# A change to a kernel

A Trainium2 kernel in Tile. Each change is traced through the code before it is run; then its result is given, and at the end why.

## The inputs

From the reference program:

~~~python
kernel_name = 'mk_adaln_ffn_d2_seqx_r2_0e5e32'
~~~

The reference program's inputs, by name, type and shape:

~~~text
x: float32 [32, 128, 1024]
itok_B_1_198: int32 [32]
itok_B_0_6: int32 [32]
L0_cond_weights: float32 [200, 128, 128]
L0_ffn_gate_w: float32 [64, 1024]
L0_ffn_wg: float32 [64, 1024, 384]
L0_ffn_wu: float32 [64, 1024, 384]
L0_ffn_wd: float32 [64, 384, 1024]
L1_cond_W: float32 [1024, 1024]
L1_cond_A: float32 [8, 16, 1024]
L1_cond_Bm: float32 [8, 1024, 16]
L1_cond_scalings: float32 [8]
L1_ffn_base_w: float32 [1024, 1024]
L1_ffn_base_b: float32 [1024]
L1_ffn_router_w: float32 [8, 1024]
L1_ffn_router_b: float32 [8]
L1_ffn_lora_A: float32 [8, 1024, 16]
L1_ffn_lora_B: float32 [8, 16, 1024]
~~~

## The kernel

This version passes the check below. Parts that the changes do not touch are left out, as marked.

~~~python
from contextlib import ExitStack
import concourse.bass as bass
import concourse.tile as tile
from concourse import mybir
from concourse.masks import make_identity
from concourse._compat import with_exitstack
F32 = mybir.dt.float32
I32 = mybir.dt.int32
U32 = mybir.dt.uint32
AF = mybir.ActivationFunctionType
ALU = mybir.AluOpType
AX = mybir.AxisListType
PSUM = bass.MemoryType.PSUM
DRAM = bass.MemoryType.DRAM
P = 128
NB = 32
NT = NB * P
H = 1024
HC = H // P
E = 64
K = 8
I = 384
IC = I // P
CAP = 256
NJ = CAP // P
LOW = -3.0e38
LORA_SCALING = 2.0
E2 = 8
R = 16
GB = 4
NX = E2 * R + E2
NO = H + NX
BLOCKS = [(0, 388), (388, 776), (776, NO)]
PIECES = [(0, 126), (126, 320), (320, 512)]
BW = 388
NS = BLOCKS[1][1]
NA = NX + R
HH = HC // 2
KC = HC + 2
NQP = NB // 2
Q = 32
NQ = P // Q
W4 = H // NQ
@with_exitstack
def kernel_body(
    ctx: ExitStack,
    tc: tile.TileContext,
    x: bass.AP,
    cond: bass.AP,
    adapter: bass.AP,
    cond_w: bass.AP,
    x_t: bass.AP,
    gate_w: bass.AP,
    wg: bass.AP,
    wu: bass.AP,
    wd: bass.AP,
    WB: bass.AP,
    AT: bass.AP,
    scal: bass.AP,
    head_w: bass.AP,
    base_b: bass.AP,
    router_b: bass.AP,
    lora_B: bass.AP,
    out: bass.AP,
):
    nc = tc.nc
    dram = ctx.enter_context(tc.tile_pool(name="dram", bufs=1, space=DRAM))
    const = ctx.enter_context(tc.tile_pool(name="const", bufs=1))
    comb = ctx.enter_context(tc.tile_pool(name="comb", bufs=1))
    hbuf = dram.tile([NT + P, H], F32, name="hbuf")
    ybuf = dram.tile([NT + P, H], F32, name="ybuf")
    ranks = dram.tile([E, NB + 1, 2, P], F32, name="ranks")
    cwbuf = dram.tile([P, HC, NS], F32, name="cwbuf")
    ident = const.tile([P, P], F32, name="ident")
    make_identity(nc, ident)
    ones = const.tile([P, P], F32, name="ones")
    nc.gpsimd.memset(ones, 1.0)
    tri = const.tile([P, P], F32, name="tri")
    nc.gpsimd.affine_select(
        tri, ones, pattern=[[1, P]], compare_op=ALU.is_ge, fill=0.0, base=0, channel_multiplier=-1
    )
    pcol = const.tile([P, 1], F32, name="pcol")
    nc.gpsimd.iota(
        pcol, pattern=[[0, 1]], base=0, channel_multiplier=1, allow_small_or_imprecise_dtypes=True
    )
    iota_t = const.tile([P, P], F32, name="iota_t")
    nc.gpsimd.iota(
        iota_t, pattern=[[1, P]], base=0, channel_multiplier=0, allow_small_or_imprecise_dtypes=True
    )
    row0 = const.tile([P, E], F32, name="row0")
    nc.gpsimd.iota(
        row0,
        pattern=[[NB + 1, E]],
        base=0,
        channel_multiplier=0,
        allow_small_or_imprecise_dtypes=True,
    )
    slotc = const.tile([P, NJ], F32, name="slotc")
    nc.gpsimd.iota(
        slotc,
        pattern=[[P, NJ]],
        base=0,
        channel_multiplier=1,
        allow_small_or_imprecise_dtypes=True,
    )
    quad = const.tile([P, 1], F32, name="quad")
    over = const.tile([P, NQ - 1], F32, name="over")
    for q in range(1, NQ):
        nc.vector.tensor_scalar(over[:, q - 1 : q], pcol, float(q * Q), None, ALU.is_ge)
    nc.vector.tensor_reduce(quad, over, AX.X, ALU.add)
    inquad = const.tile([P, 1], F32, name="inquad")
    nc.vector.tensor_scalar(inquad, quad, -float(Q), pcol, ALU.mult, ALU.add)
    qmask = const.tile([P, NQ], F32, name="qmask")
    nc.vector.tensor_scalar(qmask, iota_t[:, 0:NQ], quad, None, ALU.is_equal)
    spread = const.tile([P, P], F32, name="spread")
    nc.gpsimd.iota(
        spread,
        pattern=[[0, NQ], [1, Q]],
        base=0,
        channel_multiplier=0,
        allow_small_or_imprecise_dtypes=True,
    )
    nc.vector.tensor_scalar(spread, spread, inquad, None, ALU.is_equal)
    cond_i = const.tile([P, NB], I32, name="cond_i")
    nc.sync.dma_start(cond_i, cond.to_broadcast([P, NB]))
    cond_rows = const.tile([P, NB], I32, name="cond_rows")
    nc.vector.tensor_scalar(cond_rows, cond_i, float(P), pcol, ALU.mult, ALU.add)
    adapter_i = const.tile([P, NB], I32, name="adapter_i")
    scal_bc = const.tile([P, E2], F32, name="scal_bc")
    adapter_rows = const.tile([P, NB], I32, name="adapter_rows")
    adapter_f = const.tile([P, NB], F32, name="adapter_f")
    smask = const.tile([P, NB, E2], F32, name="smask")
    own = const.tile([P, HC], F32, name="own")
    far = const.tile([P, 1], F32, name="far")
    rb_bc = const.tile([P, E2], F32, name="rb_bc")
    G_sb = comb.tile([P, NO], F32, name="G_sb")
    wpool = ctx.enter_context(ExitStack())
    wts = wpool.enter_context(tc.tile_pool(name="wts", bufs=2, side="right"))
    fpool = ctx.enter_context(ExitStack())
    fs = fpool.enter_context(tc.tile_pool(name="fs", bufs=1))
    pf = fpool.enter_context(tc.tile_pool(name="pf", bufs=1, space=PSUM))
    slot_tok = fs.tile([P, E * NJ], I32, name="slot_tok")
    slot_w = fs.tile([P, E * NJ], F32, name="slot_w")
    slot_row = fs.tile([P, E * NJ * NQ], I32, name="slot_row")
    upto = fs.tile([P, E, NB], F32, name="upto")
    def head_block(n):
        lo, hi = BLOCKS[n]
        hw = wts.tile([P, HC * BW], F32, name=f"hw_{n}", tag="wg")
        hw = hw[:, 0 : HC * (hi - lo)].rearrange("p (j o) -> p j o", j=HC)
        sync.dma_start(hw, head_w[:, lo:hi].rearrange("(j p) o -> p j o", p=P))
        return hw
    def left_block(u, k, tag):
        wb = wts.tile([P, 3, HC, P], F32, name=f"WB_{u}_{k}", tag=tag)
        sync.dma_start(wb, WB[:, 3 * k : 3 * k + 3, :, :])
        return [wb[:, d, :, :] for d in range(3)]
    def multiplied(n, d, hw, left, pool, tag, pe):
        w = BLOCKS[n][1] - BLOCKS[n][0]
        pcw = pool.tile([P, 512], F32, name=f"pcw_{n}_{d}", tag=tag)[:, 0:w]
        for j in range(HC):
            if j == HC // 2:
                yield
            pe.matmul(pcw, left[d][:, j, :], hw[:, j, :], start=(j == 0), stop=(j == HC - 1))
        yield pcw
    def kept(ins):
        tc.keep_in_program_order(ins)
        return ins
    class InOrder:
        def __init__(self, engine):
            self.engine = engine
        def __getattr__(self, name):
            op = getattr(self.engine, name)
            return lambda *args, **kw: kept(op(*args, **kw))
# ... lines 173 to 175 left out
    def looked_up(es):
        n = len(es)
        u = es[0]
        some = upto[:, u : u + n, :]
        batch = fs.tile([P, n, NJ], F32, name=f"batch_{u}", tag="batch", bufs=3)
        rank = fs.tile([P, n, NJ], F32, name=f"rank_{u}", tag="rank", bufs=3)
        for j in range(NJ):
            past = fs.tile([P, n, NB], F32, name=f"past_{u}_{j}", tag="past")
            dve.tensor_scalar(past, some, slotc[:, j : j + 1], None, ALU.is_le)
            dve.tensor_reduce(batch[:, :, j], past, AX.X, ALU.add)
            dve.tensor_tensor(past, past, some, ALU.mult)
            dve.tensor_reduce(rank[:, :, j], past, AX.X, ALU.max)
            dve.tensor_scalar(
                rank[:, :, j], rank[:, :, j], -1.0, slotc[:, j : j + 1], ALU.mult, ALU.add
            )
        row = fs.tile([P, n, NJ], I32, name=f"row_{u}", tag="row", bufs=3)
        dve.tensor_tensor(
            row, batch, row0[:, u : u + n].unsqueeze(2).to_broadcast([P, n, NJ]), ALU.add
        )
        return {"u": u, "n": n, "batch": batch, "rank": rank, "row": row, "rk": None, "got": 0}
    def fetched(some, count):
        if some["rk"] is None:
            some["rk"] = fs.tile(
                [P, some["n"] * NJ, 2, P], F32, name=f"rkg_{some['u']}", tag="rkg", bufs=2
            )
        for s in range(some["got"], some["got"] + count):
            kept(
                nc.gpsimd.indirect_dma_start(
                    out=some["rk"][:, s, :, :].rearrange("p i t -> p (i t)"),
                    out_offset=None,
                    in_=ranks.rearrange("e b i t -> (e b) (i t)"),
                    in_offset=bass.IndirectOffsetOnAxis(
                        ap=some["row"][:, s // NJ, s % NJ : s % NJ + 1], axis=0
                    ),
                )
            )
        some["got"] += count
    def found(some, lo, hi):
        u = some["u"] + lo
        n = (hi - lo) * NJ
        flat = some["batch"][:, lo:hi, :].rearrange("p e j -> p (e j)")
        rank = some["rank"][:, lo:hi, :].rearrange("p e j -> p (e j)")
        rk = some["rk"][:, lo * NJ : hi * NJ, :, :]
        hit = fs.tile([P, n, P], F32, name=f"hit_{u}", tag="hit")
        place = fs.tile([P, n], F32, name=f"place_{u}", tag="place")
        dve.tensor_tensor(
            hit, rk[:, :, 0, :], rank.unsqueeze(2).to_broadcast([P, n, P]), ALU.is_le
        )
        dve.tensor_reduce(place, hit, AX.X, ALU.add)
        dve.tensor_tensor(
            hit,
            iota_t.unsqueeze(1).to_broadcast([P, n, P]),
            place.unsqueeze(2).to_broadcast([P, n, P]),
            ALU.is_equal,
        )
        dve.tensor_tensor(hit, hit, rk[:, :, 1, :], ALU.mult)
        mine = slice(u * NJ, u * NJ + n)
        dve.tensor_reduce(slot_w[:, mine], hit, AX.X, ALU.add)
        empty = fs.tile([P, n], F32, name=f"empty_{u}", tag="empty")
        dve.tensor_scalar(empty, flat, float(NB), pcol, ALU.is_equal, ALU.mult)
        dve.tensor_tensor(place, place, empty, ALU.add)
        tok = fs.tile([P, n], F32, name=f"tok_{u}", tag="tok")
        dve.scalar_tensor_tensor(tok, flat, float(P), place, ALU.mult, ALU.add)
        byq = fs.tile([P, n, NQ], F32, name=f"byq_{u}", tag="byq")
        dve.tensor_tensor(
            byq,
            tok.unsqueeze(2).to_broadcast([P, n, NQ]),
            qmask.unsqueeze(1).to_broadcast([P, n, NQ]),
            ALU.mult,
        )
        dve.tensor_copy(slot_tok[:, mine], tok)
        prow = pf.tile([P, 512], F32, name=f"prow_{u}", tag="prow")[:, 0 : n * NQ]
        pe.matmul(
            prow, spread, byq.rearrange("p s q -> p (s q)"), start=True, stop=True
        )
        some["prow"] = (slice(u * NJ * NQ, (u * NJ + n) * NQ), prow)
    def placed(some):
        rows, prow = some["prow"]
        dve.tensor_scalar(slot_row[:, rows], prow, float(NQ), quad, ALU.mult, ALU.add)
    quarters = hbuf.rearrange("n (a w) -> (n a) w", a=NQ)
    def gathered(e):
        halves = []
        for j in range(NJ):
            xin = fs.tile([P, NQ, W4], F32, name=f"xin_{e}_{j}", tag="xin", bufs=4)
            for q in range(NQ):
                s = (e * NJ + j) * NQ + q
                kept(
                    nc.gpsimd.indirect_dma_start(
                        out=xin[:, q, :],
                        out_offset=None,
                        in_=quarters,
                        in_offset=bass.IndirectOffsetOnAxis(
                            ap=slot_row[:, s : s + 1], axis=0
                        ),
                    )
                )
            halves.append(xin)
        return halves
    with (
        tc.tile_pool(name="a1", bufs=1) as a1,
        tc.tile_pool(name="a6", bufs=6) as a6,
        tc.tile_pool(name="a2", bufs=2) as a2,
        tc.tile_pool(name="pa_big", bufs=4, space=PSUM) as pa_big,
        tc.tile_pool(name="pa_sm", bufs=3, space=PSUM) as pa_sm,
    ):
        xs, xTs, ws = {}, {}, {}
        def loaded_turned(b):
            xTs[b] = a6.tile([P, HC, P], F32, name=f"xTb_{b}", tag="xTb", bufs=4)
            sync.dma_start(xTs[b].rearrange("p j c -> p (j c)"), x_t[b])
        def loaded_batch(b):
            ws[b] = a6.tile([P, P], F32, name=f"w_{b}", tag="w_b")
            pool.indirect_dma_start(
                out=ws[b],
                out_offset=None,
                in_=cond_w,
                in_offset=bass.IndirectOffsetOnAxis(ap=cond_rows[:, b : b + 1], axis=0),
            )
            xs[b] = a6.tile([P, H], F32, name=f"x_{b}", tag="x_t")
            sync.dma_start(xs[b], x[b])
        def scored(g):
            pxg = pa_sm.tile([P, GB, E], F32, name=f"pxg_{g}", tag="sm")
            for t in range(GB):
                xT_b = xTs.pop(g * GB + t)
                for j in range(HC):
                    pe.matmul(
                        pxg[:, t, :],
                        xT_b[:, j, :],
                        gw_sb[:, j, :],
                        start=(j == 0),
                        stop=(j == HC - 1),
                    )
            xg = a2.tile([P, GB, E], F32, name=f"xg_{g}", tag="xg")
            dve.tensor_copy(xg, pxg)
            for b in range((g + 1) * GB, min((g + 2) * GB, NB)):
                loaded_turned(b)
            return xg
        def mixed(b):
            rows = slice(b * P, (b + 1) * P)
            h_sb = a2.tile([P, H], F32, name=f"h_{b}", tag="h_sb", bufs=3)
            for n in range(2):
                cols = slice(n * 512, (n + 1) * 512)
                ph = pa_big.tile([P, 512], F32, name=f"ph_{b}_{n}", tag="big")
                pe.matmul(ph, ws[b], xs[b][:, cols], start=True, stop=True)
                if n == 0:
                    act.copy(h_sb[:, cols], ph)
                else:
                    dve.tensor_copy(h_sb[:, cols], ph)
            act.dma_start(hbuf[rows, :], h_sb)
        def carried(b):
            sync.dma_start(ybuf[b * P : (b + 1) * P, :], x[b])
        def logits(g, xg):
            plog = pa_sm.tile([P, GB, E], F32, name=f"plog_{g}", tag="sm")
            for t in range(GB):
                pe.matmul(plog[:, t, :], ws[g * GB + t], xg[:, t, :], start=True, stop=True)
            top = a2.tile([P, GB, K], F32, name=f"top_{g}", tag="top")
            left = a2.tile([P, GB, E], F32, name=f"left_{g}", tag="left")
            for t in range(GB):
                dve.max(top[:, t, :], plog[:, t, :])
                dve.match_replace(left[:, t, :], top[:, t, :], plog[:, t, :], LOW)
            nmax = a2.tile([P, GB], F32, name=f"nmax_{g}", tag="nmax")
            dve.tensor_scalar(nmax, top[:, :, 0], -1.0, None, ALU.mult)
            ex = a2.tile([P, GB, E], F32, name=f"ex_{g}", tag="ex")
            for t in range(GB):
                act.activation(ex[:, t, :], plog[:, t, :], AF.Exp, bias=nmax[:, t : t + 1])
            mask = a2.tile([P, GB, E], F32, name=f"mask_{g}", tag="mask")
            dve.tensor_scalar(mask, left, LOW, None, ALU.is_equal)
            return ex, mask
        def weights_of(g, ex, mask):
            wt = a2.tile([P, GB, E], F32, name=f"wt_{g}", tag="wt")
            dve.tensor_tensor(wt, ex, mask, ALU.mult)
            wsum = a2.tile([P, GB], F32, name=f"wsum_{g}", tag="wsum")
            dve.tensor_reduce(wsum, wt, AX.X, ALU.add)
            rsum = a2.tile([P, GB], F32, name=f"rsum_{g}", tag="rsum")
            dve.reciprocal(rsum, wsum)
            dve.tensor_tensor(wt, wt, rsum.unsqueeze(2).to_broadcast([P, GB, E]), ALU.mult)
            return wt
        def counted(g, mask, wt):
            rk_sb = a2.tile([E, GB, 2, P], F32, name=f"rk_{g}", tag="rk", bufs=1)
            for i in range(2):
                prk = pa_sm.tile([E, 2, 2, P], F32, name=f"prk_{g}_{i}", tag="sm")
                for t in range(2):
                    pe.matmul(prk[:, t, 0, :], mask[:, 2 * i + t, :], tri, start=True, stop=True)
                    pe.matmul(prk[:, t, 1, :], wt[:, 2 * i + t, :], ident, start=True, stop=True)
                act.copy(rk_sb[:, 2 * i : 2 * i + 2, :, :], prk)
            act.dma_start(ranks[:, g * GB : (g + 1) * GB, :, :], rk_sb)
            pcnt = pa_sm.tile([P, GB, E], F32, name=f"pcnt_{g}", tag="sm")
            pe.matmul(pcnt, ones, mask, start=True, stop=True)
            for t in range(GB):
                b = g * GB + t
                if b == 0:
                    dve.tensor_copy(upto[:, :, b], pcnt[:, t, :])
                else:
                    dve.tensor_tensor(upto[:, :, b], upto[:, :, b - 1], pcnt[:, t, :], ALU.add)
        def combined(n, d):
            lo, hi = BLOCKS[n]
            halves = multiplied(n, d, hws[n], lefts, pa_big, "big", pe)
            next(halves)
            yield
            pcw = next(halves)
            if d < HC:
                cw = fs.tile([P, BW], F32, name=f"cw_{n}_{d}", tag="cw", bufs=3)[:, 0 : hi - lo]
                act.copy(cw, pcw)
                act.dma_start(cwbuf[:, d, lo:hi], cw)
            else:
                act.copy(G_sb[:, lo:hi], pcw)
            yield
        gw_sb = a1.tile([P, HC, E], F32, name="gw_sb")
        loaded_turned(0)
        sync.dma_start(gw_sb.rearrange("p j e -> p (j e)"), gate_w)
        for b in range(1, GB):
            loaded_turned(b)
        for b in range(6):
            loaded_batch(b)
        zeros = a1.tile([P, 256], F32, name="zeros")
        dve.memset(zeros, 0.0)
        pad = a1.tile([E, 2, P], F32, name="pad")
        dve.memset(pad[:, 0, :], float(NT))
        dve.memset(pad[:, 1, :], 0.0)
        NG = NB // GB
        rest = [(0, d) for d in range(HC + 1)]
        xg = scored(0)
        hws = {0: head_block(0)}
        lefts = left_block("a", 0, "wd")
        for g in range(NG):
            ex, mask = logits(g, xg)
            for t in range(GB):
                b = g * GB + t
                mixed(b)
                if t == 1:
                    wt = weights_of(g, ex, mask)
                if b + 6 < NB:
                    loaded_batch(b + 6)
                if b >= 8:
                    carried(b - 8)
            if g == NG - 2:
                for buf in (hbuf, ybuf):
                    act.dma_start(
                        buf[NT : NT + P, :].rearrange("p (n c) -> p n c", c=256),
                        zeros.unsqueeze(1).to_broadcast([P, H // 256, 256]),
                    )
                act.dma_start(ranks[:, NB, :, :], pad)
            for _ in range((0, 1, 1, 1, 1, 1, 2, 2)[g]):
                for _ in combined(*rest.pop(0)):
                    pass
            if g + 1 < NG:
                xg = scored(g + 1)
                if g == 0:
                    lefts += left_block("a", 1, "wd")
                    lefts += left_block("a", 2, "wu")
                if g == 4:
                    hws[1] = head_block(1)
            counted(g, mask, wt)
        part = {0: looked_up([0, 1, 2, 3])}
        fetched(part[0], 4 * NJ)
        for b in range(NB - 8, NB):
            carried(b)
        gathers = {}
        for d in range(HC + 1):
            step = combined(1, d)
            next(step)
            if d == 2:
                found(part[0], 0, 1)
                placed(part[0])
                gathers[0] = gathered(0)
            elif d == 3:
                found(part[0], 1, 2)
                placed(part[0])
                gathers[1] = gathered(1)
            elif d == 4:
                found(part[0], 2, 4)
                part[1] = looked_up([4, 5, 6, 7])
                fetched(part[1], 4 * NJ)
            next(step)
    nc.sync.dma_start(adapter_i, adapter.to_broadcast([P, NB]))
    nc.sync.dma_start(scal_bc, scal.to_broadcast([P, E2]))
    dve.tensor_scalar(adapter_rows, adapter_i, float(P), pcol, ALU.mult, ALU.add)
    dve.tensor_copy(adapter_f, adapter_i)
    dve.tensor_tensor(
        smask,
        adapter_f.unsqueeze(2).to_broadcast([P, NB, E2]),
        iota_t[:, 0:E2].unsqueeze(1).to_broadcast([P, NB, E2]),
        ALU.is_equal,
    )
    dve.tensor_tensor(
        smask, smask, scal_bc.unsqueeze(1).to_broadcast([P, NB, E2]), ALU.mult
    )
    dve.tensor_scalar(own, iota_t[:, 0:HC], float(Q), inquad, ALU.mult, ALU.add)
    dve.tensor_scalar(far, quad, float(W4), None, ALU.mult)
    dve.tensor_scalar(own, own, far, None, ALU.add)
    nc.sync.dma_start(rb_bc, router_b.to_broadcast([P, E2]))
    with (
        tc.tile_pool(name="b1", bufs=1, reuse_waits="tile") as b1,
        tc.tile_pool(name="b2", bufs=2, reuse_waits="tile") as b2,
        tc.tile_pool(name="b3", bufs=3, reuse_waits="tile") as b3,
        tc.tile_pool(name="pb_s", bufs=4, space=PSUM, reuse_waits="tile") as pb_s,
        tc.tile_pool(name="pb_o", bufs=2, space=PSUM, reuse_waits="tile") as pb_o,
    ):
        def columns(e, halves):
            xT = b2.tile([P, HC, CAP], F32, name=f"xT_{e}", tag="xT")
            for j in range(NJ):
                dve.transpose(
                    xT[:, :, j * P : (j + 1) * P].rearrange("p j (q r) -> p q j r", r=Q),
                    halves[j].rearrange("p q (j c) -> p q j c", c=Q),
                )
            return xT
        def loaded(e):
            wg_sb = wts.tile([P, HC * BW], F32, name=f"wg_{e}", tag="wg")
            nc.sync.dma_start(wg_sb[:, 0 : HC * I], wg[e])
            wg_sb = wg_sb[:, 0 : HC * I].rearrange("p (j i) -> p j i", j=HC)
            wu_sb = wts.tile([P, HC, I], F32, name=f"wu_{e}", tag="wu")
            nc.sync.dma_start(wu_sb.rearrange("p j i -> p (j i)"), wu[e])
            wd_sb = wts.tile([P, IC, H], F32, name=f"wd_{e}", tag="wd")
            nc.sync.dma_start(wd_sb.rearrange("p i h -> p (i h)"), wd[e])
            return wg_sb, wu_sb, wd_sb
        def weight_sums(e, wg_sb, wu_sb, right):
            b11, b21 = wg_sb[:, 0:HH, :], wg_sb[:, HH:HC, :]
            b12, b22 = wu_sb[:, 0:HH, :], wu_sb[:, HH:HC, :]
            t1, t2, t4 = (
                b1.tile([P, HH, I], F32, name=f"t{k}_{e}", tag=f"t{k}") for k in (1, 2, 4)
            )
            right.update({1: b11, 2: b21, 3: b22, 4: t4, 5: t1, 6: t2, 7: b12})
            yield dve.tensor_tensor(t1, b12, b11, ALU.subtract)
            yield dve.tensor_tensor(b12, b22, b12, ALU.subtract)
            yield dve.tensor_tensor(t2, b22, t1, ALU.subtract)
            yield dve.tensor_tensor(t4, b21, t2, ALU.subtract)
        def token_sums(e, xT, left):
            a11, a12 = xT[:, 0:HH, 0:P], xT[:, HH:HC, 0:P]
            a21, a22 = xT[:, 0:HH, P:CAP], xT[:, HH:HC, P:CAP]
            s1, s2, s4 = (
                b1.tile([P, HH, P], F32, name=f"s{k}_{e}", tag=f"s{k}") for k in (1, 2, 4)
            )
            left.update({1: a11, 2: a12, 3: s4, 4: a22, 5: s1, 6: s2, 7: a21})
            yield dve.tensor_tensor(s1, a21, a22, ALU.add)
            yield dve.tensor_tensor(a21, a11, a21, ALU.subtract)
            yield dve.tensor_tensor(s2, s1, a11, ALU.subtract)
            yield dve.tensor_tensor(s4, a12, s2, ALU.subtract)
        def product(e, k, left, right):
            bank = pb_s.tile([P, 512], F32, name=f"pp_{e}_{k}", tag="pp")[:, 0:I]
            for j in range(HH):
                nc.tensor.matmul(
                    bank, left[k][:, j, :], right[k][:, j, :], start=(j == 0), stop=(j == HH - 1)
                )
            return bank
        def added(e, name, one, other):
            out = b1.tile([P, I], F32, name=f"{name}_{e}", tag=name)
            dve.tensor_tensor(out, one, other, ALU.add)
            return out
        def first_product(e, left, right):
            p1 = b1.tile([P, I], F32, name=f"p1_{e}", tag="p1", bufs=2)
            nc.scalar.copy(p1, product(e, 1, left, right))
            return p1
        def sigmoid(e, name, gate):
            h = b1.tile([P, I], F32, name=f"{name}_{e}", tag=name)
            nc.scalar.activation(h, gate, AF.Sigmoid)
            return h
        def gated(e, p1, left, right, tokens, weights):
            u2 = added(e, "u2", p1, product(e, 6, left, right))
            p5 = product(e, 5, left, right)
# ... lines 534 to 556 left out
        def turned(e, j, h):
            pt = pb_o.tile([P, 4, P], F32, name=f"pth_{e}_{j}", tag="pth", bufs=1)
            for i in range(IC):
                nc.tensor.transpose(pt[:, i, :], h[:, i * P : (i + 1) * P], ident)
            hT = b2.tile([P, IC, P], F32, name=f"hTb_{e}_{j}", tag="hTb")
            nc.scalar.copy(hT, pt[:, 0:IC, :])
            return hT
        fetch, find, place, look = {}, {0: 1}, {1: 1}, {}
# ... lines 565 to 571 left out
        left, right = {}, {}
        for _ in weight_sums(0, *mine[:2], right):
            pass
        xT = columns(0, gathers[0])
        for _ in token_sums(0, xT, left):
# ... lines 577 to 579 left out
        for e in range(E):
# ... lines 581 to 597 left out
            for j in range(NJ):
                s = e * NJ + j
                o_sb = b3.tile([P, H], F32, name=f"o_{e}_{j}", tag="o_sb")
                for n in range(2):
                    cols = slice(n * 512, (n + 1) * 512)
                    po = pb_o.tile([P, 512], F32, name=f"po_{e}_{j}_{n}", tag="po")
# ... lines 604 to 631 left out
    c1 = ctx.enter_context(tc.tile_pool(name="c1", bufs=1, reuse_waits="tile"))
    c2 = ctx.enter_context(tc.tile_pool(name="c2", bufs=2, reuse_waits="tile"))
    pc_p = ctx.enter_context(tc.tile_pool(name="pc_p", bufs=4, space=PSUM, reuse_waits="tile"))
    pc_x = ctx.enter_context(tc.tile_pool(name="pc_x", bufs=1, space=PSUM, reuse_waits="tile"))
    pc_t = ctx.enter_context(tc.tile_pool(name="pc_t", bufs=2, space=PSUM, reuse_waits="tile"))
    BM = c1.tile([P, KC, 2, 512], F32, name="BM")
    pxw = [c1.tile([P, HC, NA], F32, name=f"pxw_{i}") for i in range(2)]
    chan = c1.tile([P, 2, 512], F32, name="chan")
    nc.gpsimd.iota(
        chan.rearrange("p n c -> p (n c)"),
        pattern=[[1, H]],
        base=0,
        channel_multiplier=0,
        allow_small_or_imprecise_dtypes=True,
    )
    t1, t2, t4 = (c1.tile([P, KC // 2, 512], F32, name=f"ts{k}") for k in (1, 2, 4))
    def rows_of(k):
        return BM.rearrange("p (c k) n w -> p k c n w", k=2)[:, k]
    def map_sums(lo, hi):
        b11, b12 = rows_of(0)[:, :, 0, lo:hi], rows_of(0)[:, :, 1, lo:hi]
        b21, b22 = rows_of(1)[:, :, 0, lo:hi], rows_of(1)[:, :, 1, lo:hi]
        dve.tensor_tensor(t1[:, :, lo:hi], b12, b11, ALU.subtract)
        dve.tensor_tensor(t2[:, :, lo:hi], b22, t1[:, :, lo:hi], ALU.subtract)
        dve.tensor_tensor(b12, b22, b12, ALU.subtract)
        dve.tensor_tensor(t4[:, :, lo:hi], b21, t2[:, :, lo:hi], ALU.subtract)
# ... lines 657 to 665 left out
    def with_ones(d, lo, hi, src):
        dve.scalar_tensor_tensor(
            BM[:, d, :, lo:hi], chan[:, :, lo:hi], own[:, d : d + 1], src, ALU.is_equal, ALU.add
        )
    def loaded_x1(q, side):
        rows = ybuf[q * 2 * P : (q + 1) * 2 * P, :]
        xq = side.tile([P, 2 * NQ, W4], F32, name=f"xq_{q}", tag="xq", bufs=1)
        for a in range(NQ):
            nc.sync.dma_start(
                xq[a * Q : (a + 1) * Q, :, :],
                rows[:, a * W4 : (a + 1) * W4].rearrange("(q r) w -> r q w", r=Q),
            )
        return xq
    def own_maps(q):
        ab = c2.tile([P, 2, HC * R], F32, name=f"ab_{q}", tag="ab")
        for t in range(2):
            b = 2 * q + t
            pool.indirect_dma_start(
                out=ab[:, t, :],
                out_offset=None,
                in_=AT,
                in_offset=bass.IndirectOffsetOnAxis(ap=adapter_rows[:, b : b + 1], axis=0),
            )
        return ab
    def turned_x1(q, xq, side):
        X = side.tile([P, KC, 2 * P], F32, name=f"X_{q}", tag="X", bufs=1)
        for t in range(2):
            dve.transpose(
                X[:, 0:HC, t * P : (t + 1) * P].rearrange("p j (q r) -> p q j r", r=Q),
                xq[:, t * NQ : (t + 1) * NQ, :].rearrange("p q (j c) -> p q j c", c=Q),
            )
        return X
    def inner(q, X, ab):
        px = pc_x.tile([P, 2, NA], F32, name=f"px_{q}", tag="px")
# ... lines 700 to 711 left out
        pxs = c2.tile([P, 2, NX], F32, name=f"pxs_{q}", tag="pxs")
        act.copy(pxs, px[:, :, 0:NX])
        xm = c2.tile([P, 2, E2, R], F32, name=f"xm_{q}", tag="xm")
# ... lines 715 to 721 left out
    def turned_in(q, X, chunk, m):
        pt = pc_t.tile([P, 2, P], F32, name=f"pt_{q}_{chunk}", tag="pt")
        for t in range(2):
            pe.transpose(pt[:, t, :], m[:, t].rearrange("p e r -> p (e r)"), ident)
        act.copy(X[:, chunk, :], pt.rearrange("p t c -> p (t c)"))
    def corrected(q, X, pxs):
        pg = pc_x.tile([P, 2, NX], F32, name=f"pg_{q}", tag="pg")
        for t in range(2):
            pe.matmul(
                pg[:, t, :],
                X[:, HC + 1, t * P : (t + 1) * P],
                G_sb[:, 0:NX],
                start=True,
                stop=True,
            )
        return pg
    def routed(q, pxs, pg):
        dve.tensor_tensor(pxs, pxs, pg, ALU.add)
        lg = c2.tile([P, 2, E2], F32, name=f"lg_{q}", tag="lg")
# ... lines 741 to 743 left out
        nmax = c2.tile([P, 2], F32, name=f"nmaxc_{q}", tag="nmaxc")
        dve.tensor_reduce(nmax, lg, AX.X, ALU.max, negate=True)
        ex = c2.tile([P, 2, E2], F32, name=f"exc_{q}", tag="exc")
        top = c2.tile([P, 2, 8], F32, name=f"topc_{q}", tag="topc")
        idx = c2.tile([P, 2, 8], U32, name=f"idxc_{q}", tag="idxc")
# ... lines 749 to 753 left out
        idxf = c2.tile([P, 2, 2], F32, name=f"idxfc_{q}", tag="idxfc")
        dve.tensor_copy(idxf, idx[:, :, 0:2])
        tsum = c2.tile([P, 2], F32, name=f"tsumc_{q}", tag="tsumc")
        dve.tensor_reduce(tsum, top[:, :, 0:2], AX.X, ALU.add)
        rtop = c2.tile([P, 2], F32, name=f"rtopc_{q}", tag="rtopc")
        dve.reciprocal(rtop, tsum)
        gv = c2.tile([P, 2, 2], F32, name=f"gv_{q}", tag="gv")
# ... lines 761 to 768 left out
        pick = c2.tile([P, 2, 2, E2], F32, name=f"pick_{q}", tag="pick")
# ... lines 770 to 779 left out
        gate = c2.tile([P, 2, E2], F32, name=f"gate_{q}", tag="gate")
        dve.tensor_tensor(gate, pick[:, :, 0, :], pick[:, :, 1, :], ALU.add)
        mid = c2.tile([P, 2, E2, R], F32, name=f"mid_{q}", tag="mid")
# ... lines 783 to 789 left out
    def token_sums2(q, X):
        A = X.rearrange("p (c k) t -> p k c t", k=2)
        a11, a12 = A[:, 0, :, 0:P], A[:, 1, :, 0:P]
        a21, a22 = A[:, 0, :, P : 2 * P], A[:, 1, :, P : 2 * P]
        s1, s2, s4 = (
            c1.tile([P, KC // 2, P], F32, name=f"ss{k}_{q}", tag=f"ss{k}") for k in (1, 2, 4)
        )
        dve.tensor_tensor(s1, a21, a22, ALU.add)
        dve.tensor_tensor(s2, s1, a11, ALU.subtract)
        dve.tensor_tensor(a21, a11, a21, ALU.subtract)
        dve.tensor_tensor(s4, a12, s2, ALU.subtract)
        return {1: a11, 2: a12, 3: s4, 4: a22, 5: s1, 6: s2, 7: a21}
    hw = head_block(2)
    lefts = left_block("b", 0, "wu") + left_block("b", 1, "wd")
# ... lines 804 to 823 left out
    for d in range(HC + 1):
        _, pcw = multiplied(2, d, hw, lefts, pc_p, "pp", pe)
# ... lines 826 to 834 left out
        elif d == 3:
            X = turned_x1(0, xq, c1)
# ... lines 837 to 846 left out
    left = token_sums2(0, X)
    wpool.close()
    c3 = ctx.enter_context(tc.tile_pool(name="c3", bufs=1, side="right", reuse_waits="tile"))
    bias = c3.tile([P, 2, 512], F32, name="bias")
# ... lines 851 to 853 left out
    for q in range(NQP):
# ... lines 855 to 857 left out
        def product2(k):
            bank = pc_p.tile([P, 512], F32, name=f"pr_{u}_{k}", tag="pp")
            for c in range(KC // 2):
                pe.matmul(
                    bank, left[k][:, c, :], right[k][:, c, :], start=(c == 0), stop=(c == KC // 2 - 1)
                )
            return bank
        def summed(name, one, other, out=None):
            if out is None:
                out = c3.tile([P, 512], F32, name=f"{name}_{u}", tag=name)
            dve.tensor_tensor(out, one, other, ALU.add)
            return out
        o = [c3.tile([P, H], F32, name=f"out{t}_{u}", tag=f"out{t}", bufs=2) for t in range(2)]
        rows = [slice((2 * q + t) * P, (2 * q + t + 1) * P) for t in range(2)]
        if more:
            X = turned_x1(q + 1, xq, side)
# ... lines 874 to 890 left out
        summed("c12", u4, product2(3), o[0][:, 512:H])
        nc.sync.dma_start(out[rows[0], :], o[0])
        if more:
            turned_in(q + 1, X, HC, mid)
        p4 = product2(4)
        if more:
            left = token_sums2(q + 1, X)
        summed("c21", u3, p4, o[1][:, 0:512])
        nc.sync.dma_start(out[rows[1], :], o[1])
def kernel(
    x,
    itok_B_1_198,
    itok_B_0_6,
    L0_cond_weights,
    L0_ffn_gate_w,
    L0_ffn_wg,
    L0_ffn_wu,
# ... lines 908 to 918 left out
):
# ... lines 920 to 922 left out
    a = np.asarray
    base = a(L1_ffn_base_w).T
    head = np.concatenate(
        [a(L1_ffn_lora_A).transpose(1, 0, 2).reshape(H, E2 * R), a(L1_ffn_router_w).T]
        + [base[:, n * 512 + lo : n * 512 + hi] for lo, hi in PIECES for n in range(2)],
        axis=1,
    )
    def by_quarter(v):
        return v.reshape(NQ, HC, Q, -1).transpose(0, 2, 1, 3).reshape(P, HC, -1)
    lefts = np.concatenate(
        [
            a(L1_cond_W).reshape(HC, P, NQ, HC, Q).transpose(1, 3, 0, 2, 4).reshape(P, HC, HC, P),
            a(L1_cond_Bm).transpose(1, 0, 2).reshape(HC, P, 1, P).transpose(1, 2, 0, 3),
        ],
        axis=1,
    )
    ins = {
        "x": a(x),
        "cond": a(itok_B_1_198).reshape(1, NB),
        "adapter": a(itok_B_0_6).reshape(1, NB),
        "cond_w": a(L0_cond_weights).reshape(-1, P),
        "x_t": a(x).reshape(NB, P, HC, P).transpose(0, 3, 2, 1).reshape(NB, P, H),
        "gate_w": a(L0_ffn_gate_w).reshape(E, HC, P).transpose(2, 1, 0).reshape(P, -1),
        "wg": np.stack([by_quarter(v) for v in a(L0_ffn_wg)]).reshape(E, P, -1),
        "wu": np.stack([by_quarter(v) for v in a(L0_ffn_wu)]).reshape(E, P, -1),
        "wd": a(L0_ffn_wd).reshape(E, IC, P, H).transpose(0, 2, 1, 3).reshape(E, P, -1),
        "WB": lefts,
        "AT": np.stack([by_quarter(v.T) for v in a(L1_cond_A)]).reshape(E2 * P, -1),
        "scal": a(L1_cond_scalings).reshape(1, -1),
        "head_w": head,
        "base_b": a(L1_ffn_base_b).reshape(1, H),
        "router_b": a(L1_ffn_router_b).reshape(1, E2),
        "lora_B": a(L1_ffn_lora_B).reshape(-1, H),
    }
    nc = bacc.Bacc("TRN2", target_bir_lowering=False, num_devices=1)
    arrays, args = {}, []
    for name, v in ins.items():
        v = np.ascontiguousarray(v)
        arrays[f"in_{name}"] = v
        args.append(
            nc.dram_tensor(
# ... lines 964 to 966 left out
    args.append(nc.dram_tensor("out_y", (NT, H), F32, kind="ExternalOutput").ap())
    with tile.TileContext(nc) as tc:
        kernel_body(tc, *args)
    r = run_bass_kernel_spmd(nc, [arrays], core_ids=[0])
    return r.results[0]["out_y"].reshape(NB, P, H)
~~~

## The check

Each version is built for the chip and then run in the instruction-level simulator with its race detector on. The run must end, and the outputs must be finite and agree with the reference within bounds. A version can fail by a data race, a semaphore race, a deadlock, NaN or inf, wrong values, a read of memory that it has not written, or a refusal by the build. The simulator fills memory that was never written with NaN and refuses most reads of bytes that still belong to an earlier tile. Tile gives a tile its slot at its first write; tiles of one tag take their slots in the order in which the code first writes them, while other ready work may be reordered; a deadlock over slots is found when the kernel is built.

## Change 1, to the kernel above

~~~diff
--- before.py
+++ after.py
@@ -49,7 +49,7 @@
     cond: bass.AP,
     adapter: bass.AP,
     cond_w: bass.AP,
-    x_t: bass.AP,
+    x_q: bass.AP,
     gate_w: bass.AP,
     wg: bass.AP,
     wu: bass.AP,
@@ -75,10 +75,6 @@
     make_identity(nc, ident)
     ones = const.tile([P, P], F32, name="ones")
     nc.gpsimd.memset(ones, 1.0)
-    tri = const.tile([P, P], F32, name="tri")
-    nc.gpsimd.affine_select(
-        tri, ones, pattern=[[1, P]], compare_op=ALU.is_ge, fill=0.0, base=0, channel_multiplier=-1
-    )
     pcol = const.tile([P, 1], F32, name="pcol")
     nc.gpsimd.iota(
         pcol, pattern=[[0, 1]], base=0, channel_multiplier=1, allow_small_or_imprecise_dtypes=True
@@ -110,6 +106,14 @@
     nc.vector.tensor_reduce(quad, over, AX.X, ALU.add)
     inquad = const.tile([P, 1], F32, name="inquad")
     nc.vector.tensor_scalar(inquad, quad, -float(Q), pcol, ALU.mult, ALU.add)
+    mytok = const.tile([P, 1], F32, name="mytok")
+    nc.vector.tensor_scalar(mytok, inquad, float(NQ), quad, ALU.mult, ALU.add)
+    upon = const.tile([P, P], F32, name="upon")
+    nc.vector.tensor_scalar(upon, iota_t, mytok, None, ALU.is_ge)
+    order = const.tile([P, P], F32, name="order")
+    nc.vector.tensor_scalar(order, iota_t, mytok, None, ALU.is_equal)
+    qrow = const.tile([P, 1], F32, name="qrow")
+    nc.vector.tensor_scalar(qrow, quad, float(P), None, ALU.mult)
     qmask = const.tile([P, NQ], F32, name="qmask")
     nc.vector.tensor_scalar(qmask, iota_t[:, 0:NQ], quad, None, ALU.is_equal)
     spread = const.tile([P, P], F32, name="spread")
@@ -236,10 +240,12 @@
         dve.tensor_tensor(place, place, empty, ALU.add)
         tok = fs.tile([P, n], F32, name=f"tok_{u}", tag="tok")
         dve.scalar_tensor_tensor(tok, flat, float(P), place, ALU.mult, ALU.add)
+        quarter = fs.tile([P, n], F32, name=f"quarter_{u}", tag="quarter")
+        dve.scalar_tensor_tensor(quarter, flat, float(NQ * P), place, ALU.mult, ALU.add)
         byq = fs.tile([P, n, NQ], F32, name=f"byq_{u}", tag="byq")
         dve.tensor_tensor(
             byq,
-            tok.unsqueeze(2).to_broadcast([P, n, NQ]),
+            quarter.unsqueeze(2).to_broadcast([P, n, NQ]),
             qmask.unsqueeze(1).to_broadcast([P, n, NQ]),
             ALU.mult,
         )
@@ -251,7 +257,7 @@
         some["prow"] = (slice(u * NJ * NQ, (u * NJ + n) * NQ), prow)
     def placed(some):
         rows, prow = some["prow"]
-        dve.tensor_scalar(slot_row[:, rows], prow, float(NQ), quad, ALU.mult, ALU.add)
+        dve.tensor_scalar(slot_row[:, rows], prow, qrow, None, ALU.add)
     quarters = hbuf.rearrange("n (a w) -> (n a) w", a=NQ)
     def gathered(e):
         halves = []
@@ -278,10 +284,7 @@
         tc.tile_pool(name="pa_big", bufs=4, space=PSUM) as pa_big,
         tc.tile_pool(name="pa_sm", bufs=3, space=PSUM) as pa_sm,
     ):
-        xs, xTs, ws = {}, {}, {}
-        def loaded_turned(b):
-            xTs[b] = a6.tile([P, HC, P], F32, name=f"xTb_{b}", tag="xTb", bufs=4)
-            sync.dma_start(xTs[b].rearrange("p j c -> p (j c)"), x_t[b])
+        xs, ws, hTs, hqs, plogs, tops, lefts_of, exs, masks, wts_of = ({} for _ in range(10))
         def loaded_batch(b):
             ws[b] = a6.tile([P, P], F32, name=f"w_{b}", tag="w_b")
             pool.indirect_dma_start(
@@ -290,74 +293,73 @@
                 in_=cond_w,
                 in_offset=bass.IndirectOffsetOnAxis(ap=cond_rows[:, b : b + 1], axis=0),
             )
-            xs[b] = a6.tile([P, H], F32, name=f"x_{b}", tag="x_t")
-            sync.dma_start(xs[b], x[b])
-        def scored(g):
-            pxg = pa_sm.tile([P, GB, E], F32, name=f"pxg_{g}", tag="sm")
-            for t in range(GB):
-                xT_b = xTs.pop(g * GB + t)
-                for j in range(HC):
-                    pe.matmul(
-                        pxg[:, t, :],
-                        xT_b[:, j, :],
-                        gw_sb[:, j, :],
-                        start=(j == 0),
-                        stop=(j == HC - 1),
-                    )
-            xg = a2.tile([P, GB, E], F32, name=f"xg_{g}", tag="xg")
-            dve.tensor_copy(xg, pxg)
-            for b in range((g + 1) * GB, min((g + 2) * GB, NB)):
-                loaded_turned(b)
-            return xg
-        def mixed(b):
-            rows = slice(b * P, (b + 1) * P)
-            h_sb = a2.tile([P, H], F32, name=f"h_{b}", tag="h_sb", bufs=3)
-            for n in range(2):
-                cols = slice(n * 512, (n + 1) * 512)
-                ph = pa_big.tile([P, 512], F32, name=f"ph_{b}_{n}", tag="big")
-                pe.matmul(ph, ws[b], xs[b][:, cols], start=True, stop=True)
-                if n == 0:
-                    act.copy(h_sb[:, cols], ph)
-                else:
-                    dve.tensor_copy(h_sb[:, cols], ph)
-            act.dma_start(hbuf[rows, :], h_sb)
+            xs[b] = a6.tile([P, HC, P], F32, name=f"x_{b}", tag="x_q")
+            sync.dma_start(xs[b].rearrange("p j c -> p (j c)"), x_q[b])
         def carried(b):
             sync.dma_start(ybuf[b * P : (b + 1) * P, :], x[b])
-        def logits(g, xg):
-            plog = pa_sm.tile([P, GB, E], F32, name=f"plog_{g}", tag="sm")
+        def mixed(b):
+            hT = a2.tile([P, HC, P], F32, name=f"hT_{b}", tag="hT", bufs=4)
+            x_b, w_b = xs.pop(b), ws.pop(b)
+            for n in range(2):
+                ph = pa_big.tile([P, HH, P], F32, name=f"ph_{b}_{n}", tag="big")
+                for j in range(HH):
+                    pe.matmul(ph[:, j, :], x_b[:, n * HH + j, :], w_b, start=True, stop=True)
+                act.copy(hT[:, n * HH : (n + 1) * HH, :], ph)
+            hTs[b] = hT
+        def as_rows(b):
+            hqs[b] = a2.tile([P, NQ, HC, Q], F32, name=f"hq_{b}", tag="hq", bufs=3)
+            dve.transpose(
+                hqs[b].rearrange("p b j c -> p j b c"),
+                hTs[b].rearrange("p j (b i) -> p j b i", i=Q),
+            )
+        def stored(b):
+            act.dma_start(
+                hbuf[b * P : (b + 1) * P, :], hqs.pop(b).rearrange("p b j c -> p (b j c)")
+            )
+        def logits(b):
+            g, t = divmod(b, GB)
+            if t == 0:
+                plogs[g] = pa_sm.tile([P, GB, E], F32, name=f"plog_{g}", tag="sm")
+            hT = hTs[b]
+            for j in range(HC):
+                pe.matmul(
+                    plogs[g][:, t, :],
+                    hT[:, j, :],
+                    gw_sb[:, j, :],
+                    start=(j == 0),
+                    stop=(j == HC - 1),
+                )
+        def topped(b):
+            g, t = divmod(b, GB)
+            if t == 0:
+                tops[g] = a2.tile([P, GB, K], F32, name=f"top_{g}", tag="top")
+                lefts_of[g] = a2.tile([P, GB, E], F32, name=f"left_{g}", tag="left")
+            dve.max(tops[g][:, t, :], plogs[g][:, t, :])
+            dve.match_replace(lefts_of[g][:, t, :], tops[g][:, t, :], plogs[g][:, t, :], LOW)
+            if t == GB - 1:
+                nmax = a2.tile([P, GB], F32, name=f"nmax_{g}", tag="nmax")
+                dve.tensor_scalar(nmax, tops[g][:, :, 0], -1.0, None, ALU.mult)
+                masks[g] = a2.tile([P, GB, E], F32, name=f"mask_{g}", tag="mask")
+                dve.tensor_scalar(masks[g], lefts_of[g], LOW, None, ALU.is_equal)
+                exs[g] = nmax
+        def powers(g):
+            nmax = exs[g]
+            exs[g] = a2.tile([P, GB, E], F32, name=f"ex_{g}", tag="ex")
             for t in range(GB):
-                pe.matmul(plog[:, t, :], ws[g * GB + t], xg[:, t, :], start=True, stop=True)
-            top = a2.tile([P, GB, K], F32, name=f"top_{g}", tag="top")
-            left = a2.tile([P, GB, E], F32, name=f"left_{g}", tag="left")
-            for t in range(GB):
-                dve.max(top[:, t, :], plog[:, t, :])
-                dve.match_replace(left[:, t, :], top[:, t, :], plog[:, t, :], LOW)
-            nmax = a2.tile([P, GB], F32, name=f"nmax_{g}", tag="nmax")
-            dve.tensor_scalar(nmax, top[:, :, 0], -1.0, None, ALU.mult)
-            ex = a2.tile([P, GB, E], F32, name=f"ex_{g}", tag="ex")
-            for t in range(GB):
-                act.activation(ex[:, t, :], plog[:, t, :], AF.Exp, bias=nmax[:, t : t + 1])
-            mask = a2.tile([P, GB, E], F32, name=f"mask_{g}", tag="mask")
-            dve.tensor_scalar(mask, left, LOW, None, ALU.is_equal)
-            return ex, mask
-        def weights_of(g, ex, mask):
+                act.activation(
+                    exs[g][:, t, :], plogs[g][:, t, :], AF.Exp, bias=nmax[:, t : t + 1]
+                )
+        def weights_of(g):
             wt = a2.tile([P, GB, E], F32, name=f"wt_{g}", tag="wt")
-            dve.tensor_tensor(wt, ex, mask, ALU.mult)
+            dve.tensor_tensor(wt, exs[g], masks[g], ALU.mult)
             wsum = a2.tile([P, GB], F32, name=f"wsum_{g}", tag="wsum")
             dve.tensor_reduce(wsum, wt, AX.X, ALU.add)
             rsum = a2.tile([P, GB], F32, name=f"rsum_{g}", tag="rsum")
             dve.reciprocal(rsum, wsum)
             dve.tensor_tensor(wt, wt, rsum.unsqueeze(2).to_broadcast([P, GB, E]), ALU.mult)
-            return wt
-        def counted(g, mask, wt):
-            rk_sb = a2.tile([E, GB, 2, P], F32, name=f"rk_{g}", tag="rk", bufs=1)
-            for i in range(2):
-                prk = pa_sm.tile([E, 2, 2, P], F32, name=f"prk_{g}_{i}", tag="sm")
-                for t in range(2):
-                    pe.matmul(prk[:, t, 0, :], mask[:, 2 * i + t, :], tri, start=True, stop=True)
-                    pe.matmul(prk[:, t, 1, :], wt[:, 2 * i + t, :], ident, start=True, stop=True)
-                act.copy(rk_sb[:, 2 * i : 2 * i + 2, :, :], prk)
-            act.dma_start(ranks[:, g * GB : (g + 1) * GB, :, :], rk_sb)
+            wts_of[g] = wt
+        def counted(g):
+            mask, wt = masks[g], wts_of[g]
             pcnt = pa_sm.tile([P, GB, E], F32, name=f"pcnt_{g}", tag="sm")
             pe.matmul(pcnt, ones, mask, start=True, stop=True)
             for t in range(GB):
@@ -366,6 +368,15 @@
                     dve.tensor_copy(upto[:, :, b], pcnt[:, t, :])
                 else:
                     dve.tensor_tensor(upto[:, :, b], upto[:, :, b - 1], pcnt[:, t, :], ALU.add)
+            for i in range(2):
+                rk_sb = a2.tile([E, 2, 2, P], F32, name=f"rk_{g}_{i}", tag="rk")
+                prk = pa_sm.tile([E, 2, 2, P], F32, name=f"prk_{g}_{i}", tag="sm")
+                for t in range(2):
+                    pe.matmul(prk[:, t, 0, :], mask[:, 2 * i + t, :], upon, start=True, stop=True)
+                    pe.matmul(prk[:, t, 1, :], wt[:, 2 * i + t, :], order, start=True, stop=True)
+                act.copy(rk_sb, prk)
+                two = slice(g * GB + 2 * i, g * GB + 2 * i + 2)
+                act.dma_start(ranks[:, two, :, :], rk_sb)
         def combined(n, d):
             lo, hi = BLOCKS[n]
             halves = multiplied(n, d, hws[n], lefts, pa_big, "big", pe)
@@ -379,52 +390,70 @@
             else:
                 act.copy(G_sb[:, lo:hi], pcw)
             yield
+        loaded_batch(0)
         gw_sb = a1.tile([P, HC, E], F32, name="gw_sb")
-        loaded_turned(0)
         sync.dma_start(gw_sb.rearrange("p j e -> p (j e)"), gate_w)
-        for b in range(1, GB):
-            loaded_turned(b)
-        for b in range(6):
+        for b in range(1, 6):
             loaded_batch(b)
         zeros = a1.tile([P, 256], F32, name="zeros")
         dve.memset(zeros, 0.0)
         pad = a1.tile([E, 2, P], F32, name="pad")
         dve.memset(pad[:, 0, :], float(NT))
         dve.memset(pad[:, 1, :], 0.0)
-        NG = NB // GB
         rest = [(0, d) for d in range(HC + 1)]
-        xg = scored(0)
-        hws = {0: head_block(0)}
-        lefts = left_block("a", 0, "wd")
-        for g in range(NG):
-            ex, mask = logits(g, xg)
-            for t in range(GB):
-                b = g * GB + t
-                mixed(b)
-                if t == 1:
-                    wt = weights_of(g, ex, mask)
-                if b + 6 < NB:
-                    loaded_batch(b + 6)
-                if b >= 8:
-                    carried(b - 8)
-            if g == NG - 2:
+        copies = iter(range(NB))
+        def some_rows():
+            for _ in combined(*rest.pop(0)):
+                pass
+        for b in range(NB):
+            mixed(b)
+            if b >= 1:
+                as_rows(b - 1)
+                stored(b - 1)
+            if b >= 2:
+                logits(b - 2)
+            if b >= 3:
+                topped(b - 3)
+            g, t = divmod(b - 7, GB)
+            if t == 0 and g >= 0:
+                powers(g)
+                weights_of(g)
+            elif t == 1 and g >= 0:
+                counted(g)
+            if b + 6 < NB:
+                loaded_batch(b + 6)
+            if b == 2:
+                hws = {0: head_block(0)}
+                lefts = left_block("a", 0, "wd")
+            if b == 5:
+                lefts += left_block("a", 1, "wd")
+            if b == 9:
+                lefts += left_block("a", 2, "wu")
+            if b == 22:
+                hws[1] = head_block(1)
+            for _ in range(2 if b in (12, 16, 20, 24) else int(b >= 4)):
+                carried(next(copies))
+            if b in (8, 11, 14, 17, 20, 23, 26):
+                some_rows()
+            if b == 25:
                 for buf in (hbuf, ybuf):
                     act.dma_start(
                         buf[NT : NT + P, :].rearrange("p (n c) -> p n c", c=256),
                         zeros.unsqueeze(1).to_broadcast([P, H // 256, 256]),
                     )
                 act.dma_start(ranks[:, NB, :, :], pad)
-            for _ in range((0, 1, 1, 1, 1, 1, 2, 2)[g]):
-                for _ in combined(*rest.pop(0)):
-                    pass
-            if g + 1 < NG:
-                xg = scored(g + 1)
-                if g == 0:
-                    lefts += left_block("a", 1, "wd")
-                    lefts += left_block("a", 2, "wu")
-                if g == 4:
-                    hws[1] = head_block(1)
-            counted(g, mask, wt)
+        logits(NB - 2)
+        as_rows(NB - 1)
+        stored(NB - 1)
+        topped(NB - 3)
+        topped(NB - 2)
+        some_rows()
+        logits(NB - 1)
+        topped(NB - 1)
+        powers(NB // GB - 1)
+        weights_of(NB // GB - 1)
+        some_rows()
+        counted(NB // GB - 1)
         part = {0: looked_up([0, 1, 2, 3])}
         fetched(part[0], 4 * NJ)
         for b in range(NB - 8, NB):
@@ -940,9 +969,9 @@
         "x": a(x),
         "cond": a(itok_B_1_198).reshape(1, NB),
         "adapter": a(itok_B_0_6).reshape(1, NB),
-        "cond_w": a(L0_cond_weights).reshape(-1, P),
-        "x_t": a(x).reshape(NB, P, HC, P).transpose(0, 3, 2, 1).reshape(NB, P, H),
-        "gate_w": a(L0_ffn_gate_w).reshape(E, HC, P).transpose(2, 1, 0).reshape(P, -1),
+        "cond_w": a(L0_cond_weights).reshape(-1, Q, NQ).transpose(0, 2, 1).reshape(-1, P),
+        "x_q": a(x).reshape(NB, P, NQ, HC, Q).transpose(0, 1, 3, 2, 4).reshape(NB, P, H),
+        "gate_w": by_quarter(a(L0_ffn_gate_w).T).reshape(P, -1),
         "wg": np.stack([by_quarter(v) for v in a(L0_ffn_wg)]).reshape(E, P, -1),
         "wu": np.stack([by_quarter(v) for v in a(L0_ffn_wu)]).reshape(E, P, -1),
         "wd": a(L0_ffn_wd).reshape(E, IC, P, H).transpose(0, 2, 1, 3).reshape(E, P, -1),
~~~

### Trace

1. Hunks in order.
- The argument `x_t` becomes `x_q`.
- `tri` is removed.
- New const tiles `mytok` [128,1], `upon` and `order` [128,128], `qrow` [128,1].
- `found`: new tile `quarter` (pool `fs`) feeds `byq`.
- `placed`: `slot_row = prow + qrow`.
- `loaded_turned` and `scored` are removed (tags `xTb`, `xg`); `xs[b]` is [128,8,128], tag `x_q`.
- `mixed` writes `hT` (4 slots) through tag `big`. `as_rows` and `stored` write `hq` (3 slots) and `hbuf`.
- `logits`, `topped`, `powers` split the routing; `plog` stays on tag `sm` (3 banks).
- `counted` uses `upon` and `order`, with `rk` at [64,2,2,128] and 2 slots.
- The group loop becomes a per-batch loop with a hand-written tail.
- Host layouts of `cond_w`, `x_q`, `gate_w` change.

2. Layout of `hT`. The host gives `x_q[b][tok, j, 32a+c] = x[tok, 256a+32j+c]`. The new `cond_w` has column 32s+i equal to old column 4i+s. `pe.matmul(ph[:, j, :], x_b[:, n * HH + j, :], w_b, ...)` therefore yields `hT[32a+c, j, 32s+i]` = h of token 4i+s, channel 256a+32j+c. `ph` is [128,4,128] fp32, 2048 bytes, one bank. Each matmul is its own start/stop group on disjoint columns, so nothing accumulates and the data of earlier columns stays.

3. Do stored rows match the gather index? The Trainium skill, "VectorE: DVE Perf Modes", states that the DVE transpose works on independent 32×32 blocks. So `hq[32a+i, s, j, c] = hT[32a+c, j, 32s+i]`. `stored` puts this in `hbuf` row 128B+32a+i, so the `quarters` row is (128B+32a+i)·4+s = 512B+128a+(4i+s). The index built is `flat*512 + place + qrow`, with `qrow = quad*128`. The two agree. An empty slot has flat = 32 and reaches at most 16384+127+384 = 16895, below 4224·4 = 16896, inside the zeroed pad rows.

4. Token order in the routing. `logits` contracts `hT[:, j, :]` with `gw_sb[:, j, :]`, which `by_quarter` lays out on the same partitions 32a+c. Output partition 32s+i is token 4i+s, which is `mytok = inquad*4 + quad`. `upon[p,t] = (t >= mytok)` and `order[p,t] = (t == mytok)` put ranks and weights back in token order. `iota_t`, `inquad` and `quad` are written above these lines, and `mytok` before its two readers. The values are consistent.

5. SBUF per partition. Gone: `xTb` 16384, `x_t` 24576, `h_sb` 12288, `xg` 2048, `rk` 4096, `tri` 512, total 59904 bytes. New: `x_q` 24576, `hT` 16384, `hq` 12288, `rk` 2·2048, `upon` and `order` 1024, total 58368, plus three small tiles. The total shrinks.

6. Iterators and lists. `carried(next(copies))` runs once for b = 4..31 (28 calls) and once more at 12, 16, 20, 24: 32 calls, exactly the length of `copies`. The kept tail `for b in range(NB - 8, NB): carried(b)` writes `ybuf` batches 24..31 a second time with the same bytes. `ybuf` is a pool tile whose write-after-write dependences Tile tracks, so the repeat is ordered. `some_rows` runs 7 times in the loop and twice after, matching the 9 entries of `rest`. d = 0 runs at b = 8 (`lefts[0:3]` from b = 2), d = 3 at b = 17 (from b = 5), d = 6 at b = 26 (from b = 9). Tags `wd` and `wg` each hold two tiles in two slots.

7. Slots. `hT_b` is last read by `logits(b)` on trip b+2, and four slots cover that. `plog_g` is first written on trip 4g+2 and last read by `powers(g)` on trip 4g+7. `plog_{g+1}` opens on trip 4g+6. At `counted(g)`, trip 4g+8, only `plog_{g+1}` is live, so `pcnt` and `prk_0` take the two free banks and `prk_1` waits for the DVE adds or the `act.copy`, both earlier in program order. No cycle shows there.

8. Coverage of the per-batch stages. In the loop `as_rows` and `stored` cover 0..30, `logits` 0..29, `topped` 0..28. The tail adds `as_rows(31)`, `stored(31)`, `logits(30)`, `logits(31)`, `topped(29)`, `topped(30)`, `topped(31)`. These are complete.

9. Coverage of the per-group stages, from `g, t = divmod(b - 7, GB)`.
- b = 0..6: g is negative and both guards fail.
- b = 7: (0,0), `powers(0)`, `weights_of(0)`; `topped(3)` ran at b = 6.
- b = 8: (0,1), `counted(0)`.
- b = 19: (3,0); b = 20: (3,1), `counted(3)`.
- b = 27: (5,0); b = 28: (5,1), `counted(5)`.
- b = 29, 30: (5,2), (5,3), nothing.
- b = 31: (6,0), `powers(6)`, `weights_of(6)`.

`counted(6)` would need b = 32, and `range(NB)` ends at 31. Does the tail supply it? Its only call is `counted(NB // GB - 1)`, which is `counted(7)`. The old loop ran `counted(g, mask, wt)` for all eight groups; the new code runs it for 0..5 and 7.

10. What group 6 leaves unwritten. `counted` is the only printed writer of `upto` and of `ranks[:, two, :, :]`. So `upto[:, :, 24:28]` and `ranks[:, 24:28]` get no write in this phase. In `counted(7)`, t = 0 gives b = 28, and `dve.tensor_tensor(upto[:, :, b], upto[:, :, b - 1], pcnt[:, t, :], ALU.add)` reads `upto[:, :, 27]`. No memset covers `upto`. The left-out lines 173 to 175 are unchanged, and the remaining left-out parts come later in the program. This read meets bytes that nothing wrote.

11. What follows. If the read is let through, the NaN fill passes to columns 28..31. `looked_up([0, 1, 2, 3])` then reads all 32 columns in `dve.tensor_scalar(past, some, ...)`, and `past * some` carries NaN into `past`. The tokens of batches 24 and up are not routed properly on any schedule.

12. Does the missing call upset the build? `mask_6` is still read by `weights_of(6)`, and `wt_6` is read only by its own instructions, so both release. `mask_7` and `wt_7` take the slots of group 5, whose readers ran at b = 28. In the tail `plog_6` is done at b = 31 and `plog_7` after `powers(7)`, which leaves banks for `counted(7)`. No slot wait depends on `counted(6)`. The rest of `gated`, `inner`, `routed` and `kernel` is partly left out and is not judged.

13. Weighing. Layouts, indices, space and slots close in steps 2 to 8 and 12. The omission of `counted(6)` is certain on every schedule. Its first effect is the read of the never-written `upto[:, :, 27]` in `counted(7)`; NaN in `upto` and wrong routing come after that read. The forecast is a failure by a read of unwritten memory, with a NaN report as the second possibility.

Verdict before the run: it reads memory that it has not written, or goes out of bounds (chance of passing: 2 in 100).

### Result

The version read memory that it had not written, or went out of bounds.

~~~text
RuntimeError: Attempt to read data for sbuf tensor upto_128 (id: 35) accessed memory that's uninitialized
~~~

## Trying a fix

Steps 9 and 10 found it: the uninitialized `upto_128` is the tile `upto`, whose column 27 `counted(7)` reads. The repair must supply `counted(6)`, before `counted(7)` and after `weights_of(6)`. The place after `topped(NB - 3)` continues the loop's order for trip 32.

~~~diff
--- before.py
+++ after.py
@@ -447,4 +447,5 @@
         stored(NB - 1)
         topped(NB - 3)
+        counted(NB // GB - 2)
         topped(NB - 2)
         some_rows()
~~~

The added call writes `upto` columns 24 to 27 and `ranks` batches 24 to 27 before `counted(7)`. Of the three `sm` banks only `plog_7` is held, so `pcnt_6` and `prk_6_0` fit and `prk_6_1` waits for one of them, as in the loop. The larger doubt is a value or race fault later in the program that the early stop hid; the traced layouts and indices make that unlikely. Chance of passing: 88 in 100.

The patched version passed the check.

The run confirms that with `counted(6)` supplied the whole program ends with right values and no race report; the patched version was not run on a chip. The patch cures the fault and gives up no part of the change. By the printed code the call could also stand elsewhere in the tail before `counted(NB // GB - 1)`. No run tested a hunk of the change alone, so none is proven by itself.

## Why change 1 failed

The rule comes from the code: each column of `upto` is a running sum on the one before, so each group must be counted, in order. Before the change, one loop body held the stages of a group from `logits` to `counted` and called `counted(g, mask, wt)` in each of its eight trips. That protected the sum without any tail.

On a chip. A chip would be harmed too (not run): the code would read stale SBUF bytes as counts, and the 512 tokens of batches 24..27 would have no ranks.

The trace in hindsight. Step 9 decided it by running the schedule to its last trip and comparing with the tail; step 10 followed the gap to its reader. Step 10 rested partly on left-out lines, and the message confirms that nothing there writes the missing bytes in time. The NaN path of step 11 was not run: the simulator refused the read itself, which settles the doubt left in step 13. The patched version leaves the second `carried(b)` of batches 24..31 from step 6 in place, and the check accepts it. The layouts of steps 2 to 4 also stand in the patched version.

To carry over. When a per-group loop is rewritten as a per-batch pipeline with lagged stages and a hand-written tail, list for each stage the indices that the loop reaches and those that the tail adds, and confirm that together they cover the whole range. Stages with different lags can leave different numbers of calls to the tail.
